# A change to a kernel

A Trainium2 kernel in raw Bass. Each change is traced through the code before it is run; then its result is given, and at the end why.

## The inputs

From the reference program:

~~~python
kernel_name = 'mk_flamingo_gated_d1_seqx_r4_28e059'
~~~

The reference program's inputs, by name, type and shape:

~~~text
x: float32 [16, 256, 512]
ctx_2048: float32 [16, 256, 512]
g_xattn: float32 [1]
g_ffn: float32 [1]
L0_xattn_time_decay: float32 [512]
L0_xattn_time_first: float32 [512]
L0_ffn_router: float32 [512, 8]
L0_ffn_w_up_gate: float32 [8, 512, 704]
L0_ffn_w_down: float32 [8, 352, 512]
L0_ffn_shared_w_up_gate: float32 [512, 2816]
L0_ffn_shared_w_down: float32 [1408, 512]
~~~

## The kernel

This version passes the check below. Parts that the changes do not touch are left out, as marked.

~~~python
from collections import namedtuple
from contextlib import ExitStack
import concourse.bass as bass
from concourse import mybir
F32, F16, U32 = mybir.dt.float32, mybir.dt.float16, mybir.dt.uint32
ALU, ACT, AX = mybir.AluOpType, mybir.ActivationFunctionType, mybir.AxisListType
P = 128
BATCH, STEPS, D = 16, 256, 512
KT = D // P
TILES = BATCH * STEPS // P
UNITS = BATCH
UT = STEPS // P
UN = UT * P
# ... lines 14 to 17 left out
E, TOPK, I, J = 8, 2, 352, 1408
# ... lines 19 to 30 left out
NPOS = NTOK * TOPK // P + E - 1
START = [max(0, NPOS - ET * (E - e)) for e in range(E)]
HOMES = 3
STAGED = 8
LOAD_AHEAD = 4
SECOND = 5
TABLE_AT = 9
SECOND_AT = {2: [0], 3: [1, 2], 4: [3], 5: [4], 6: [5, 6], 7: [7], 8: [8, 9], 9: [10]}
EARLY = 2
EARLY_SLOTS = [(v, m) for v in (12, 13, 14) for m in (0, 5, 7, 10)][:WCH]
EARLY_AT = {slot: q for q, slot in enumerate(EARLY_SLOTS)}
EARLY_LOAD_AT = {((v, m + 1) if m + 1 < JT else (v + 1, 0)): q + 2 for q, (v, m) in enumerate(EARLY_SLOTS) if q + 2 < WCH}
SMALL = 9728
TABS = 6
PSTEPS = 8
PMADE = 10
CMADE = 6 + 6 + 4 + E - 1
HELD = 3
PE_TURNED = 2
SQ = 32
FIRST_HELD = UNITS - HELD
HTILES = HELD * UT
SP_N = 3
LOOP = (1, 6)
FIRST_AT = {
    "stats_x": (-21, -16),
    "norm_k": (-19, -13),
    "turn_k": (-18, -12),
    "exp_k": (-18, -12),
    "factors": (-16, -10),
    "turn_v": (-16, -10),
    "load_v": (-16, -10),
    "den": (-14, -9),
    "num": (-13, -8),
    "divide": (-12, -7),
    "turn_y": (-11, -6),
    "add_y": (-10, -5),
    "norm_x2": (-9, -4),
    "split_x": (-8, -3),
    "logits": (-6, -1),
    "choose": (-6, 1),
# ... lines 72 to 97 stand in the diff
UP_LO_AT = {(-2, 7): [0], (-2, 9): [1], (-1, 2): [2], (-1, 4): [3], (-1, 5): [4], (-1, 9): [5], (-1, 10): [6],
            (0, 0): [7], (0, 2): [8], (0, 4): [9], (0, 5): [10]}
DN_HI_AT = {(0, 5): [0], (0, 6): [1], (0, 7): [2], (0, 9): [3], (0, 10): [4, 5], (1, 0): [6], (1, 1): [7],
            (1, 3): [8], (1, 5): [9], (1, 6): [10]}
DN_LO_AT = {(0, 7): [0], (0, 8): [1], (0, 9): [2], (0, 10): [3], (1, 0): [4, 5], (1, 2): [6, 7], (1, 4): [8],
            (1, 5): [9], (1, 7): [10]}
W_LOAD_AT = {(-2, 6): [4, 5], (-2, 9): [6, 7], (-1, 1): [8], (-1, 2): [9, 10]}
D_LOAD_AT = {(0, 3): range(0, 4), (0, 4): range(4, 8), (0, 5): range(8, JT)}
class Unit(namedtuple("Unit", "n i")):
    @property
    def v(self):
        return 2 * self.n + self.i
    @property
    def par(self):
        return self.i % 2
    @property
    def half(self):
        return self.n + self.i // 2
    @property
    def fixed(self):
        return isinstance(self.n, int)
    def shift(self, d):
        return Unit(self.n, self.i + d)
    def exists(self):
        return not self.fixed or 0 <= self.v < UNITS
    def tile(self, k):
        return UT * self.v + k
class Route(namedtuple("Route", "i base c0 nt at")):
    @property
    def pre(self):
        return self.nt + 2
    @property
    def end(self):
        return self.base + self.pre + 8
def group_route(g):
    return Route(g, 14 * g, GT * g, GT, 0)
LAST = [Route(GROUPS - 1, 14 * (GROUPS - 1), TILES - GT, UT, 0), Route(GROUPS, 14 * (GROUPS - 1) + 12, TILES - UT, UT, UT)]
def turned_by_pe(u):
    return u.fixed and u.v < PE_TURNED
def tiles_at(stage, u, s):
    found = []
    for table, first in ((FIRST_AT, True), (STAGE_AT, False)):
        for k, o in enumerate(table[stage]):
            v = u.shift(-(o // JT))
            if o % JT == s and v.exists() and turned_by_pe(v) == first:
                found.append((v, k))
    return found
def key(u, s):
    return (u.v, s) if u.fixed else None
def build(nc, x, ctx_in, g_x, g_f, t_decay, t_first, router, w_ug, w_dn, s_ug, s_dn, out):
    es = ExitStack()
    with es:
        def sb(name, shape, dt):
            return es.enter_context(nc.sbuf_tensor(name, shape, dt))
        def pb(name, shape):
            return es.enter_context(nc.psum_tensor(name, shape, F32))
        def sem(name):
            return es.enter_context(nc.semaphore(name))
# ... lines 156 to 162 stand in the diff
        HW = JT * 2 * UN
        hreg = sb("hreg", [P, 3 * HW], F16)
        xT = sb("xT", [P, 2, 2, KT, UN], F16)
        srng = sb("srng", [P, 3, UN], F32)
        wkv = sb("wkv", [P, 7700], F32)
        wsp = hreg[:, 2 * HW:2 * HW + 2 * (1024 + 3 * D)].bitcast(F32)
        sU = wreg[:, 0:JT * 2048].rearrange("p (m g h k c) -> p m g h k c", m=JT, g=2, h=2, k=KT)
        sD = wreg[:, JT * 2048:JT * 3072].rearrange("p (j h c) -> p j h c", j=JT, h=2)
        hh = hreg[:, :].rearrange("p (u j h t) -> p u j h t", u=3, j=JT, h=2)
        ust = ([acc[:, (16 + 2 * m) * D:(18 + 2 * m) * D] for m in range(8)] +
               [hreg[:, HW + 2048 * r:HW + 2048 * (r + 1)].bitcast(F32) for r in range(2)] + [wsp[:, 0:1024]])
        ust = [t.rearrange("p (g k c) -> p g k c", g=2, k=KT) for t in ust]
        dst = ([acc[:, (12 + j) * D:(13 + j) * D] for j in range(4)] +
               [acc[:, (8 + j) * D:(9 + j) * D] for j in range(4)] +
               [wsp[:, 1024 + D * j:1024 + D * (j + 1)] for j in range(3)])
        at = [0]
        def carve(words):
            a = wkv[:, at[0]:at[0] + words]
            at[0] += words
            return a
        ctxb = [carve(D) for _ in range(2)]
        kbuf = carve(D)
        ek = carve(D)
        scan_in = carve(2 * KT * SEG).rearrange("p (n k s) -> p n k s", n=2, k=KT)
        scan_out = carve(2 * KT * SEG).rearrange("p (n k s) -> p n k s", n=2, k=KT)
        nd = carve(2 * D).rearrange("p (n k t) -> p n k t", n=2, k=KT)
        y_of_nd = nd[:, 0].rearrange("p k t -> p (k t)")
        decay = carve(KT * SEG).rearrange("p (k s) -> p k s", k=KT)
        xln = [carve(D) for _ in range(2)]
        x16 = [carve(D).bitcast(F16) for _ in range(2)]
        assert at[0] == 7700
        UW = 2 * 2 * KT * I
        EW = UW + IT * 2 * D
        home = acc[:, 0:HOMES * EW // 2].bitcast(F16).rearrange("p (n c) -> p n c", n=HOMES)
        eU = [home[:, n, 0:UW].rearrange("p (g h k c) -> p g h k c", g=2, h=2, k=KT) for n in range(HOMES)]
        eD = [home[:, n, UW:EW].rearrange("p (j h c) -> p j h c", j=IT, h=2) for n in range(HOMES)]
        at[0] = 0
        xg = [xT[:, 0].rearrange("p h k t -> p (h k t)")[:, 2 * D * r:2 * D * (r + 1)] for r in range(2)]
        xg += [carve(D).bitcast(F16) for r in range(2)]
        xgT = carve(4 * KT * P).bitcast(F16).rearrange("p (r h k t) -> p r h k t", r=4, h=2, k=KT)
        ostage = [carve(D) for _ in range(3)]
# ... lines 204 to 219 left out
        assert fr[0] <= FIRST_HELD * UT * D
        wst = [acc[:, 2 * EW // 2 + D * r:2 * EW // 2 + D * (r + 1)] for r in range(2)]
        assert 2 * EW // 2 + 2 * D <= SMALL
# ... lines 223 to 250 left out
        wst += wst + [freed(D) for _ in range(SECOND - 2)]
        assert fr[0] <= HOMES * EW // 2
        sUw = wreg[:, 0:JT * 2048].bitcast(F32)
        wst += [sUw[:, D * r:D * (r + 1)] for r in range(STAGED)]
        sums = sUw[:, STAGED * D:(STAGED + HTILES) * D].rearrange("p (j c) -> p j c", j=HTILES)
# ... lines 256 to 292 left out
        PT = pb("PT", [P, 512])
# ... lines 294 to 299 left out
        x_in = [[sem(f"x_in{p}{k}") for k in range(UT)] for p in range(2)]; v_in = [sem(f"v_in{r}") for r in range(2)]
        bn_done = [sem(f"bn{n}") for n in range(2)]; inv_done = [sem(f"inv{n}") for n in range(2)]
        k_out = sem("k_out"); k_in = sem("k_in"); y_out = sem("y_out"); y_in = sem("y_in")
# ... lines 303 to 306 left out
        rcp_done = sem("rcp_done"); y_done = sem("y_done"); y_turned = sem("y_turned"); x2_done = sem("x2_done")
        xln_ready = sem("xln_ready"); xhi_ready = sem("xhi_ready"); xlo_ready = sem("xlo_ready")
# ... lines 309 to 337 left out
                return []
            return [(n + EARLY, q) for q in range(WCH) if (q // 2 if q < 6 else q - 3) == m]
        ew_in = [sem(f"ew_in{r}") for r in range(2 + SECOND + STAGED)]
        ew_hi = sem("ew_hi"); ew_lo = sem("ew_lo")
        eup_ready = sem("eup_ready"); esilu_done = sem("esilu_done"); eh_ready = sem("eh_ready")
        ehhi_ready = sem("ehhi_ready"); ehlo_ready = sem("ehlo_ready")
        eh_turned = sem("eh_turned"); edown_ready = sem("edown_ready"); ostaged = sem("ostaged")
        rows_added = [sem(f"rows_added{r}") for r in range(2)]; moe_started = sem("moe_started")
        sums_in = sem("sums_in")
        combined = sem("combined"); out_stored = sem("out_stored")
        def acc_tile(c):
            return acc[:, bass.ds(c * D, D)]
        block = es.enter_context(nc.Block())
        x_rows, ctx_rows, out_rows = (t.rearrange("b t d -> (b t) d") for t in (x, ctx_in, out))
        ug_v = s_ug.rearrange("(k p) (g m c) -> p g m k c", p=P, g=2, m=JT)
        dn_v = s_dn.rearrange("(j p) c -> p j c", p=P)
        MOE_PARTS = FIRST_HELD + 1
        EARLY_PARTS = 11
        up_set = [(PU[0], PU[1]), (PU[2], PL)]
        def ring_of(u, m):
            n = JT * u.v + m
            if m >= SP_N:
                return n - SP_N + 1
            if u.fixed and u.v == 0:
                return None
            return JT * (u.v - 1) + max(q for q in range(JT) if q % SP_N == m) + 1
        @block.sync
        def _(sp):
            def wait_alone(s, v):
                sp.wait_ge(s, v)
                sp.sem_inc(sp_waits, 1)
            def load_x(u, k):
                c = u.tile(k)
                sp.dma_start(acc_tile(c), x_rows[bass.ds(c * P, P), :]).then_inc(x_in[u.par][k], 16)
            def load_blocks(buf, rows, landed):
                for q in range(P // SQ):
                    sp.dma_start(buf[q * SQ:(q + 1) * SQ, :].rearrange("p (k b j) -> p k b j", k=KT, j=SQ),
                                 rows.rearrange("(b i) (k q j) -> q i k b j", i=SQ, k=KT, j=SQ)[q]).then_inc(landed, 16)
            def store_k(c):
                wait_alone(k_norm, c + 1)
                sp.dma_start(k_d, kbuf).then_inc(k_out, 16)
# ... lines 379 to 390 stand in the diff
                else:
                    load_blocks(ctxb[r], ctx_rows[bass.ds(c * P, P), :], v_in[r])
            def load_u(m):
                for g in range(2):
                    sp.dma_start(ust[m][:, g], ug_v[:, g, m]).then_inc(wu_in[m], 16)
            def load_d(j):
                sp.dma_start(dst[j], dn_v[:, j]).then_inc(wd_in[j], 16)
            def turn_and_store(u, k):
                c = u.tile(k)
                wait_alone(xlo_ready, c + 1)
                if not (u.fixed and u.v < 2):
                    wait_alone(up_ready, JT * (u.v - 1))
                sp.dma_start_transpose(
                    xT[:, u.par, :, :, k * P:(k + 1) * P].rearrange("p h k t -> p (h k) t"), x16[k]).then_inc(x_turned[k], 16)
                sp.dma_start(xhl_d[bass.ds(c * P, P), :], x16[k]).then_inc(xhl_stored[k], 16)
            def start_sums(u):
                wait_alone(down_added, UT * u.v + UT)
                sp.dma_start(moe_d[bass.ds(u.v * UN, UN), :].rearrange("(j p) d -> p j d", p=P),
                             acc[:, bass.ds(u.v * UT * D, UT * D)].rearrange("p (j d) -> p j d", j=UT)).then_inc(moe_started, 16)
            def load_chunk(e, q):
                w = WCH * e + q
                r = chunk_home(w)[0]
                if e == 0 and w >= 2:
                    sp.wait_ge(ew_lo, w - 1)
                elif e == 1:
                    sp.wait_ge(ew_lo, max(WCH, w - SECOND + 1))
                elif w >= EARLY * WCH + STAGED:
                    sp.wait_ge(ew_lo, w - STAGED + 1)
                if q < 2 * KT:
                    k, g = q // 2, q % 2
                    sp.dma_start(wst[r][:, 0:I], w_ug[e, k * P:(k + 1) * P, g * I:(g + 1) * I]).then_inc(ew_in[r], 16)
                else:
                    j = q - 2 * KT
                    sp.dma_start(wst[r][0:IM[j], :], w_dn[e, j * P:j * P + IM[j], :]).then_inc(ew_in[r], 16)
            def unit(u, first=0):
# ... lines 426 to 435 stand in the diff
                            load_ctx(v.tile(k) + 2, k)
                    for m in W_LOAD_AT.get(key(u, s), ()):
                        load_u(m)
                    for v, k in tiles_at("split_x", u, s):
                        turn_and_store(v, k)
                        if v.shift(2).exists():
                            if u.fixed and u.v in (1, 2):
                                sp.wait_ge(wd_lo, 5 if u.v == 1 and k == 0 else 6 if u.v == 1 else JT)
                                sp.wait_ge(wu_lo, JT)
# ... lines 445 to 452 stand in the diff
                        load_d(j)
                    if key(u, s) == (0, 7):
                        sp.wait_ge(pmade, PMADE)
                        sp.dma_start(moe_d[NTOK - HTILES * P:NTOK + 4 * P, :].rearrange("(p a) (b c) -> p (a b) c", p=P, c=P),
                                     zeros[:, :].unsqueeze(1).to_broadcast([P, (HTILES + 4) * KT, P])).then_inc(moe_started, 16)
            for k in range(UT):
                load_x(Unit(0, 0), k)
                load_ctx(k, k)
            load_u(0)
            for k in range(UT):
                load_x(Unit(0, 1), k)
            for m in range(1, 4):
                load_u(m)
            unit(Unit(0, -2), 1)
            for v in range(-1, 2):
                unit(Unit(0, v))
            with sp.Fori(*LOOP) as n:
                for i in range(2):
                    unit(Unit(n, i))
            for v in range(2 * LOOP[1], UNITS - 1):
                if v == EARLY_SLOTS[0][0]:
                    sp.wait_ge(moe_started, 16 * EARLY_PARTS)
                    for q in range(2):
                        load_chunk(0, q)
                unit(Unit(0, v))
            def turn_slots(t):
                sp.wait_ge(gathered[t % 4], 16 * (t // 4 + 1))
                if t >= 4:
                    wait_alone(eup_ready, t - 3)
                sp.dma_start_transpose(xgT[:, t % 4].rearrange("p h k t -> p (h k) t"), xg[t % 4]).then_inc(xg_turned[t % 4], 16)
            sp.wait_ge(moe_started, 16 * MOE_PARTS)
            for q in range(WCH):
                load_chunk(1, q)
            for t in range(4):
                turn_slots(t)
            sp.wait_ge(up_ready, JT * UNITS)
            for t in range(LOAD_AHEAD):
                for e, q in chunks_at(t):
                    load_chunk(e, q)
            for t in range(NPOS):
                if t + 4 < NPOS:
# ... lines 494 to 496 left out
            for r in range(2):
                sp.wait_ge(rows_added[r], 16 * ((NPOS + 1 - r) // 2))
            held = FIRST_HELD * UN
            sp.dma_start(sums, moe_d[held:NTOK, :].rearrange("(j p) d -> p j d", p=P)).then_inc(sums_in, 16)
            for lo in range(0, held, held // 2):
                sp.dma_start(out_rows[lo:lo + held // 2, :].rearrange("(p a) d -> p (a d)", p=P),
                             moe_d[lo:lo + held // 2, :].rearrange("(p a) d -> p (a d)", p=P)).then_inc(out_stored, 16)
            for c in range(FIRST_HELD * UT, TILES):
                sp.wait_ge(combined, HTILES)
                sp.wait_ge(down_added, c + 1)
                sp.dma_start(out_rows[c * P:(c + 1) * P, :], acc[:, c * D:(c + 1) * D]).then_inc(out_stored, 16)
            sp.wait_ge(out_stored, 16 * (2 + HTILES))
            sp.wait_ge(moe_started, 16 * MOE_PARTS)
            for r in range(2):
                sp.wait_ge(xhl_stored[r], 16 * UNITS)
            sp.wait_ge(slots_sent, 16 * TOPK * TILES)
        @block.gpsimd
        def _(pool):
# ... lines 515 to 539 left out
            def wait_alone(s, v):
                pool.wait_ge(s, v)
                pool.sem_inc(pool_waits, 1)
# ... lines 543 to 552 left out
            def factors(c):
# ... lines 554 to 591 left out
            def unit(u, first=0):
                for s in range(first, JT):
# ... lines 594 to 597 left out
                    for v, k in tiles_at("factors", u, s):
                        factors(v.tile(k))
                    for v, k in tiles_at("den", u, s):
                        add_den(v.tile(k))
                    for v, k in tiles_at("num", u, s):
                        add_num(v.tile(k))
                    for v, k in tiles_at("add_y", u, s):
# ... lines 605 to 611 left out
                    for v, k in tiles_at("stats_x", u, s):
# ... lines 613 to 668 left out
            for r in LAST:
                for t in range(UT):
# ... lines 671 to 703 left out
        def _(act):
# ... lines 705 to 714 left out
            def wait_alone(s, v):
                act.wait_ge(s, v)
                act.sem_inc(act_waits, 1)
# ... lines 718 to 727 left out
            def norm_k(c):
# ... lines 729 to 732 left out
            def exp_k(c):
# ... lines 734 to 736 left out
                act.activation(ek, PT[:, :], ACT.Exp).then_inc(ek_ready, 1)
            def norm_x2(u, k):
                c = u.tile(k)
                if not (u.fixed and u.v == 0):
                    wait_alone(xlo_ready, c - 1)
# ... lines 742 to 744 left out
                act.activation(xln[k], acc_tile(c), ACT.Identity, bias=nmr[:, 1:2], scale=rstd[:, 1:2]).then_inc(xln_ready, 1)
                act.activation(x16[k][:, 0:D], acc_tile(c), ACT.Identity, bias=nmr[:, 1:2],
# ... lines 747 to 762 left out
            def hidden_hi(u, m, buf):
                n = JT * u.v + m
                r = m % SP_N
                if m == 0:
# ... lines 767 to 770 left out
                    elif buf < 2:
                        act.wait_ge(down_ready, UT * (u.v - 1))
# ... lines 773 to 779 left out
            def unit(u, first=0, also=None):
                for s in range(first, JT):
                    for v, k in tiles_at("norm_x2", u, s):
                        norm_x2(v, k)
                    for v, k in tiles_at("norm_k", u, s):
                        norm_k(v.tile(k))
                    for v, k in tiles_at("exp_k", u, s):
                        exp_k(v.tile(k))
# ... lines 788 to 854 left out
        def _(pe):
# ... lines 856 to 859 left out
            def turn_k(u, k):
# ... lines 861 to 866 left out
                turn(PT, kbuf).then_inc(k_turned, 1)
            def turn_v(u, k):
# ... lines 869 to 875 left out
            def turn_y(u, k):
# ... lines 877 to 879 left out
                turn(PT, y_of_nd).then_inc(y_turned, 1)
            def logits(u, k):
# ... lines 882 to 902 left out
            def up_pair(u, m, attend, attend_late):
                n = JT * u.v + m
                r = m % SP_N
                if m == 0:
                    for k in range(UT):
# ... lines 908 to 922 left out
                                           start=(kt == 0 and a + b == 0), stop=(kt == KT - 1 and a == 1))
                            done += 1
                mm.then_inc(up_ready, 1)
            def turn_table():
                pe.wait_ge(slots_back, 16)
                pe.wait_ge(v_used, TILES)
                pe.wait_ge(psteps, PSTEPS + 2)
                pe.matmul(PR[:, 0:NPOS], tokt[:, :, 0], Pm, start=True, stop=False)
                pe.matmul(PR[:, 0:NPOS], lane, spare, start=False, stop=False)
                pe.matmul(PR[:, 0:NPOS], ones, spare_at, start=False, stop=True).then_inc(slots_turned, 1)
                pe.matmul(PR[:, NPOS:2 * NPOS], tokt[:, :, 1], Pm, start=True, stop=True).then_inc(slots_turned, 1)
            def count_all():
                r = LAST[1]
                pe.wait_ge(rsteps, r.base + r.pre + 2)
                pe.matmul(PL[0:E * ET, 0:E], pref[:, 1, 0:E * ET], ohx[:, 0, :], start=True, stop=True).then_inc(counts_ready, 1)
            def place_homes():
                pe.wait_ge(psteps, PSTEPS)
                pe.matmul(PL[0:1, E:E + NPOS], home_of, Pm, start=True, stop=True).then_inc(homes_turned, 1)
                pe.matmul(PL[0:1, E + NPOS:E + 2 * NPOS], one, Pm, start=True, stop=True).then_inc(homes_turned, 1)
            def down_block(u, j):
                if u.fixed and u.v == 0:
                    pe.wait_ge(wd_lo, j + 1)
                elif j == 0:
                    pe.wait_ge(down_added, UT * u.v)
                pe.wait_ge(hlo_ready, JT * u.v + j + 1)
                for t in range(UT):
                    for a, b in ((0, 0), (0, 1), (1, 0)):
                        mm = pe.matmul(PD[t][:, :], hh[:, u.par, j, a, t * P:(t + 1) * P], sD[:, j, b, :],
                                       start=(j == 0 and a + b == 0), stop=(j == JT - 1 and a == 1))
                    if j == JT - 1:
                        mm.then_inc(down_ready, 1)
            def unit(u, first=0):
                for s in range(first, JT):
                    for v, k in tiles_at("turn_k", u, s):
                        if turned_by_pe(v):
                            turn_k(v, k)
                    def attend():
                        for v, k in tiles_at("turn_v", u, s):
                            if turned_by_pe(v):
                                turn_v(v, k)
# ... lines 963 to 969 stand in the diff
                            if u.v == UNITS - 1 and s == 5:
                                place_homes()
                        elif u.par == 1 and s == 8 and not (u.fixed and u.v < 0):
                            positions(group_route(u.half), UT * u.v + 3)
                    def attend_late():
                        for v, k in tiles_at("turn_y", u, s):
                            if turned_by_pe(v):
                                turn_y(v, k)
                    if u.fixed and u.v < 0:
                        attend()
                        attend_late()
                    else:
                        if u.fixed and u.v == UNITS - 1 and s == TABLE_AT:
                            turn_table()
                        up_pair(u, s, attend, attend_late)
                    if s > 0 and not (u.fixed and not 1 <= u.v <= FIRST_HELD):
                        down_block(u.shift(-1), s - 1)
                        if s == JT - 1:
                            down_block(u.shift(-1), s)
            pe.wait_ge(pmade, PMADE)
            pe.wait_ge(tab_in, 32)
            pe.transpose(PR[:, 0:2 * KT], tab_rows, ident[0:2 * KT, 0:2 * KT]).then_inc(tab_turned, 1)
            unit(Unit(0, -2), 1)
            for v in range(-1, 2):
                unit(Unit(0, v))
            with pe.Fori(*LOOP) as n:
                for i in range(2):
                    unit(Unit(n, i))
            for v in range(2 * LOOP[1], UNITS):
                unit(Unit(0, v))
            def home_at(t):
                return pe.value_load(homes[0:1, t:t + 1], min_val=0, max_val=HOMES - 1)
            def weights(h, lo, rows, cols):
                return home[0:rows, bass.ds(h, 1), lo:lo + cols].rearrange("p n c -> p (n c)")
            def expert_up(t, h, between):
                for e in range(E):
                    if START[e] == t:
                        pe.wait_ge(ew_lo, WCH * (e + 1))
                pe.wait_ge(xg_turned[t % 4], 16 * (t // 4 + 1))
                if t >= 2:
# ... lines 1010 to 1028 left out
            def expert_down(t, h):
# ... lines 1030 to 1032 left out
                for m in range(IT):
                    M = IM[m]
                    for a, b in ((0, 0), (0, 1), (1, 0)):
                        mm = pe.matmul(PD[t % 2][:, :], ehT[0:M, t % 2, a, m * P:(m + 1) * P],
                                       weights(h, UW + (m * 2 + b) * D, M, D),
                                       start=(m == 0 and a + b == 0), stop=(m == IT - 1 and a == 1))
                mm.then_inc(edown_ready, 1)
            def held_down(u, t):
                PX = (PD, (PT, PR))[u % 2][t]
                if u == UNITS - 1:
                    pe.wait_ge(down_added, UT * (u - 2) + t + 1)
# ... lines 1044 to 1053 left out
            pe.wait_ge(down_added, FIRST_HELD * UT)
# ... lines 1055 to 1066 left out
            for u in range(FIRST_HELD + 1, UNITS):
                if u % 2 == 0:
                    pe.wait_ge(ostaged, NPOS)
                for t in range(UT):
                    held_down(u, t)
        @block.vector
        def _(dve):
            def wait_alone(s, v):
                dve.wait_ge(s, v)
                dve.sem_inc(dve_waits, 1)
            def decay_table():
                dve.wait_ge(exps, 2)
                dve.tensor_copy(decay[:, :, 3:SEG], decay[:, :, 2].unsqueeze(2).to_broadcast([P, KT, SEG - 3])).then_inc(tabs, 1)
                dve.tensor_copy(decay[:, :, 1], decay[:, :, 2]).then_inc(tabs, 1)
                dve.memset(decay[:, :, 0], 0.0).then_inc(tabs, 1)
                dve.memset(lt[:, :], 0.0).then_inc(tabs, 1)
                dve.memset(topv[:, :], 0.0).then_inc(tabs, 1)
                dve.wait_ge(tabs, TABS - 1)
            def gate_table():
                dve.wait_ge(exps, 4)
                dve.tensor_scalar(gates[:, 0:1], gates[:, 3:4], 1.0 / (WS * HS), None, ALU.mult).then_inc(tabs, 1)
                dve.wait_ge(rhi, 1)
                dve.scalar_tensor_tensor(out=rt_w[:, 1], in0=rt_f[:, :, :], scalar=WS, in1=rt_w[:, 0],
                                         op0=ALU.mult, op1=ALU.subtract).then_inc(rlo, 1)
                dve.wait_ge(tabs, TABS)
            dve.wait_ge(tab_turned, 1)
            dve.tensor_scalar(e12[:, 1, :], PR[:, 0:KT], 0.0, None, ALU.min).then_inc(consts, 1)
            dve.tensor_scalar(e12[:, 0, :], PR[:, 0:KT], 0.0, -1.0, ALU.max, ALU.mult).then_inc(consts, 1)
            def stats(c, n):
                if not (isinstance(c, int) and c == 0):
                    wait_alone(inv_done[n], 3 * c)
                dve.bn_stats(bn[:, n, :], acc_tile(c)).then_inc(bn_done[n], 1)
                wait_alone(bn_done[n], 2 * c + 1)
                dve.bn_aggr(mv[:, n, :], bn[:, n, :]).then_inc(bn_done[n], 1)
            def stats_x(u, k):
                wait_alone(x_in[u.par][k], 16 * (u.half + 1))
                stats(u.tile(k), 0)
            def den(u, k):
                c = u.tile(k)
                v = PR[:, :].rearrange("p (k t) -> p k t", k=KT)
                dve.wait_ge(k2_ready, c + 1)
                if k == 0:
                    dve.memset(scan_in[:, :, :, 0], 0.0).then_inc(carried, 1)
                    dve.memset(nd[:, 1, :, 0], 1.0).then_inc(nd_ready, 1)
                else:
                    dve.wait_ge(scanned, c)
                    dve.tensor_copy(scan_in[:, :, :, 0], scan_out[:, :, :, P]).then_inc(carried, 1)
# ... lines 1114 to 1121 stand in the diff
                    dve.wait_ge(summed, c)
                dve.tensor_tensor_scan(scan_out[:, 1].rearrange("p k s -> p (k s)"), decay.rearrange("p k s -> p (k s)"),
                                       scan_in[:, 1].rearrange("p k s -> p (k s)"), 0.0, ALU.mult, ALU.add).then_inc(scanned_d, 1)
            def turn_v(u, k):
                c = u.tile(k)
                dve.wait_ge(v_used, c)
                dve.wait_ge(v_in[k], 64 * (u.v + 1) - 48 * PE_TURNED)
                dve.transpose(PR[:, :], ctxb[k]).then_inc(v_turned, 1)
            def turn_k(c):
                wait_alone(k_in, 64 * (c + 1 - UT * PE_TURNED))
                dve.wait_ge(x2_done, c - 1)
                dve.transpose(PT[:, :], kbuf).then_inc(k_turned, 1)
            def turn_y(u, k):
                c = u.tile(k)
                wait_alone(y_in, 64 * (c + 1 - UT * PE_TURNED))
                if u.fixed and u.v == UNITS - 1 and k == 1:
# ... lines 1138 to 1144 stand in the diff
                dve.tensor_tensor(scan_in[:, 0, :, 1:SEG], v, scan_in[:, 1, :, 1:SEG], ALU.mult).then_inc(v_used, 1)
                dve.wait_ge(v_used, c + 1)
                dve.tensor_tensor_scan(scan_out[:, 0].rearrange("p k s -> p (k s)"), decay.rearrange("p k s -> p (k s)"),
                                       scan_in[:, 0].rearrange("p k s -> p (k s)"), 0.0, ALU.mult, ALU.add).then_inc(scanned, 1)
            def divide(c):
                wait_alone(summed_d, c + 1)
                dve.reciprocal(nd[:, 1], nd[:, 1]).then_inc(rcp_done, 1)
                dve.wait_ge(rcp_done, c + 1)
                dve.wait_ge(summed, c + 1)
                dve.tensor_tensor(nd[:, 0], nd[:, 0], nd[:, 1], ALU.mult).then_inc(y_done, 1)
            def add_y(c):
                dve.wait_ge(y_turned, c + 1)
                dve.scalar_tensor_tensor(out=acc_tile(c), in0=PT[:, :], scalar=gates[:, 2:3], in1=acc_tile(c),
                                         op0=ALU.mult, op1=ALU.add).then_inc(x2_done, 1)
                wait_alone(x2_done, c + 1)
                stats(c, 1)
            def split_x(u, k):
                c = u.tile(k)
                dve.wait_ge(xln_ready, c + 1)
                dve.wait_ge(xhi_ready, c + 1)
                dve.tensor_tensor(x16[k][:, D:2 * D], xln[k], x16[k][:, 0:D], ALU.subtract).then_inc(xlo_ready, 1)
            def choose_experts(c):
                dve.wait_ge(logits_ready, c + 1)
                dve.tensor_reduce(lt[:, :], PL[:, 0:2 * E].rearrange("p (n e) -> p e n", n=2), AX.X, ALU.add).then_inc(logits_taken, 1)
                wait_alone(logits_taken, c + 1)
                dve.max(top8[:, :], lt[:, :]).then_inc(top_steps, 1)
                wait_alone(top_steps, 4 * c + 1)
                dve.max_index(top8i[:, :], top8[:, :], lt[:, :]).then_inc(top_steps, 1)
                dve.wait_ge(top_steps, 4 * c + 2)
                dve.tensor_copy(topv[:, bass.ds(2 * c, 2)], top8[:, 0:2]).then_inc(top_steps, 1)
                dve.tensor_copy(topi[:, bass.ds(2 * c, 2)], top8i[:, 0:2]).then_inc(top_steps, 1)
            def hidden(u, m):
                n = JT * u.v + m
                r = m % SP_N
                dve.wait_ge(silu_done, n + 1)
                dve.scalar_tensor_tensor(out=srng[:, r, :], in0=PU[r][:, UN:2 * UN], scalar=HS / WS, in1=srng[:, r, :],
                                         op0=ALU.mult, op1=ALU.mult).then_inc(h_ready, 1)
            def hidden_lo(u, m, buf):
                n = JT * u.v + m
                r = m % SP_N
                dve.wait_ge(hlo_ready, n)
# ... lines 1186 to 1282 left out
            def unit(u, first=0, also=None):
                for s in range(first, JT):
                    if not (u.fixed and u.v < 0):
                        w = u if s > 0 else u.shift(-1)
                        if w.exists():
                            hidden(w, (s - 1) % JT)
                        if u.fixed and u.v == UNITS - 1 and s >= 2:
                            hidden_lo(u, s - 2, 2)
                    if s == 0 and not (u.fixed and not 2 <= u.v < FIRST_HELD + 2):
                        for t in range(UT):
                            add_down(UT * (u.v - 2) + t, t, PD)
                    for v, k in tiles_at("turn_y", u, s):
                        if not turned_by_pe(v):
                            turn_y(v, k)
                    for v, k in tiles_at("add_y", u, s):
                        add_y(v.tile(k))
                    for v, k in tiles_at("choose", u, s):
                        if k == 1 and not (u.fixed and u.v == UNITS - 1):
                            choose_experts(v.tile(k))
                    if u.fixed and u.v == UNITS - 1 and s == 0:
                        choose_experts(TILES - 1)
                    for v, k in tiles_at("stats_x", u, s):
                        stats_x(v, k)
                    for v, k in tiles_at("split_x", u, s):
                        split_x(v, k)
                    for v, k in tiles_at("turn_k", u, s):
                        if not turned_by_pe(v):
                            turn_k(v.tile(k))
                    for v, k in tiles_at("divide", u, s):
                        divide(v.tile(k))
                    for v, k in tiles_at("den", u, s):
                        if v.fixed and v.v == 0 and k == 0:
                            decay_table()
                        den(v, k)
                    for v, k in tiles_at("num", u, s):
                        num(v, k)
                        if v.fixed and v.v == 0 and k == 0:
                            gate_table()
                    for v, k in tiles_at("turn_v", u, s):
                        if not turned_by_pe(v):
                            turn_v(v, k)
                    for v, k in tiles_at("choose", u, s):
                        if k == 0:
                            choose_experts(v.tile(k))
# ... lines 1327 to 1333 stand in the diff
                        if u.v == UNITS - 1 and s == 10:
                            place_drains()
                        if u.v == UNITS - 1 and s == 6:
                            place_experts()
# ... lines 1338 to 1344 stand in the diff
                            if u.fixed and u.v == UNITS - 3:
# ... lines 1346 to 1354 stand in the diff
            unit(Unit(0, -2), 1)
            for v in range(-1, 2):
                unit(Unit(0, v))
            with dve.Fori(*LOOP) as n:
                for i in range(2):
                    unit(Unit(n, i))
            def weights_lo(e, q):
                w = WCH * e + q
                r = chunk_home(w)[0]
                dve.wait_ge(ew_hi, w + 1)
                if q < 2 * KT:
                    hi, lo = (eU[e % HOMES][:, q % 2, a, q // 2] for a in range(2))
                    dve.scalar_tensor_tensor(out=lo, in0=wst[r][:, 0:I], scalar=WS, in1=hi,
                                             op0=ALU.mult, op1=ALU.subtract).then_inc(ew_lo, 1)
                else:
                    j = q - 2 * KT
                    hi, lo = (eD[e % HOMES][0:IM[j], j, a] for a in range(2))
                    dve.scalar_tensor_tensor(out=lo, in0=wst[r][0:IM[j], :], scalar=WS, in1=hi,
                                             op0=ALU.mult, op1=ALU.subtract).then_inc(ew_lo, 1)
            def early_lo(v, m):
                if (v, m) in EARLY_AT:
                    weights_lo(0, EARLY_AT[v, m])
            for v in range(2 * LOOP[1], UNITS - 1):
                unit(Unit(0, v), 0, lambda m: early_lo(v, m))
            def second_lo(m):
                for q in SECOND_AT.get(m, ()):
                    weights_lo(1, q)
            unit(Unit(0, UNITS - 1), 0, second_lo)
            end = Unit(0, UNITS - 1)
            hidden(end, JT - 1)
            hidden_lo(end, JT - 2, 2)
            hidden_lo(end, JT - 1, 2)
            def expert_hidden(t):
                dve.wait_ge(esilu_done, t + 1)
                dve.scalar_tensor_tensor(out=eh[:, t % 2, 0:I], in0=up_set[t % 2][1][:, 0:I], scalar=HS / WS,
                                         in1=eh[:, t % 2, 0:I], op0=ALU.mult, op1=ALU.mult).then_inc(eh_ready, 1)
            def expert_lo(t):
                dve.wait_ge(ehhi_ready, t + 1)
                dve.tensor_tensor(ehT[:, t % 2, 1, :], PR[:, 0:IT * P], ehT[:, t % 2, 0, :], ALU.subtract).then_inc(ehlo_ready, 1)
            for t in range(NPOS + 1):
                if t == 2:
                    add_down(FIRST_HELD * UT, 0, (PT, PR))
# ... lines 1397 to 1401 left out
            add_down(FIRST_HELD * UT + 1, 1, (PT, PR))
            wait_alone(down_added, FIRST_HELD * UT + 2)
            dve.wait_ge(sums_in, 16)
            for t in range(HTILES):
                c = FIRST_HELD * UT + t
                dve.tensor_tensor(acc_tile(c), sums[:, t], acc_tile(c), ALU.add).then_inc(combined, 1)
            dve.wait_ge(combined, HTILES)
            for c in range(FIRST_HELD * UT + 2, TILES):
                add_down(c, c % UT, (PD, (PT, PR))[c // UT % 2])
_INS = ["x", "ctx_2048", "g_xattn", "g_ffn", "L0_xattn_time_decay", "L0_xattn_time_first", "L0_ffn_router",
        "L0_ffn_w_up_gate", "L0_ffn_w_down", "L0_ffn_shared_w_up_gate", "L0_ffn_shared_w_down"]
def kernel(**inputs):
# ... lines 1414 to 1418 left out
    for name in _INS:
        a = np.ascontiguousarray(inputs[name])
        arrays[f"in_{name}"] = a
        args.append(nc.dram_tensor(f"in_{name}", a.shape, mybir.dt.from_np(a.dtype), kind="ExternalInput").ap())
    args.append(nc.dram_tensor("out_0", (BATCH, STEPS, D), F32, kind="ExternalOutput").ap())
    build(nc, *args)
    return run(nc, [arrays], core_ids=[0]).results[0]["out_0"]
~~~

## The check

Each version is built for the chip and then run in the instruction-level simulator with its race detector on. The run must end, and the outputs must be finite and agree with the reference within bounds. A version can fail by a data race, a semaphore race, a deadlock, NaN or inf, wrong values, a read of memory that it has not written, or a refusal by the build. The simulator fills memory that was never written with NaN and refuses most reads of bytes that still belong to an earlier tile.

## Change 1, to the kernel above

~~~diff
--- before.py
+++ after.py
@@ -72,26 +72,26 @@
     "store_k": (), "load_k": (), "store_y": (), "load_y": (),
 }
 STAGE_AT = {
-    "stats_x": (-24, -19),
-    "norm_k": (-23, -17),
-    "store_k": (-23, -17),
-    "load_k": (-22, -16),
-    "turn_k": (-19, -13),
-    "exp_k": (-18, -12),
-    "factors": (-18, -12),
-    "turn_v": (-18, -12),
-    "load_v": (-17, -11),
-    "den": (-16, -11),
-    "num": (-15, -10),
-    "divide": (-14, -9),
-    "store_y": (-14, -9),
-    "load_y": (-13, -8),
-    "turn_y": (-11, -5),
-    "add_y": (-10, -5),
-    "norm_x2": (-9, -4),
-    "split_x": (-8, -3),
-    "logits": (-6, -1),
-    "choose": (-6, 4),
+    "stats_x": (-24, -20),
+    "norm_k": (-23, -19),
+    "store_k": (-23, -19),
+    "load_k": (-22, -18),
+    "turn_k": (-19, -16),
+    "exp_k": (-18, -14),
+    "factors": (-17, -13),
+    "turn_v": (-18, -13),
+    "load_v": (-17, -10),
+    "den": (-16, -12),
+    "num": (-15, -11),
+    "divide": (-14, -10),
+    "store_y": (-13, -9),
+    "load_y": (-12, -8),
+    "turn_y": (-9, -6),
+    "add_y": (-9, -6),
+    "norm_x2": (-7, -4),
+    "split_x": (-6, -3),
+    "logits": (-4, -1),
+    "choose": (-4, 3),
 }
 UP_HI_AT = {(-2, 5): [0], (-2, 7): [1], (-2, 8): [2], (-2, 10): [3], (-1, 1): [4], (-1, 4): [5], (-1, 5): [6],
             (-1, 6): [7], (-1, 9): [8], (-1, 10): [9], (0, 1): [10]}
@@ -156,7 +156,7 @@
         xhl_d = nc.dram_tensor("xhl_d", (NTOK, 2 * D), F16, kind="Internal").ap()
         moe_d = nc.dram_tensor("moe_d", (NTOK + 4 * P, D), F32, kind="Internal").ap()
         k_d = nc.dram_tensor("k_d", (P, D), F32, kind="Internal").ap()
-        y_d = nc.dram_tensor("y_d", (P, D), F32, kind="Internal").ap()
+        y_d = nc.dram_tensor("y_d", (UT, P, D), F32, kind="Internal").ap()
         slot_d = nc.dram_tensor("slot_d", (TRASH + TOPK * NTOK, 2), F32, kind="Internal").ap()
         acc = sb("acc", [P, TILES * D], F32)
         wreg = sb("wreg", [P, JT * 3 * 1024], F16)
@@ -379,12 +379,14 @@
             def load_k(c):
                 wait_alone(k_out, 16 * (c + 1 - UT * PE_TURNED))
                 load_blocks(kbuf, k_d, k_in)
-            def store_y(c):
+            def store_y(c, k):
                 wait_alone(y_done, c + 1)
-                sp.dma_start(y_d, y_of_nd).then_inc(y_out, 16)
-            def load_y(c):
+                wait_alone(y_turned, c - 1)
+                sp.dma_start(y_d[k], y_of_nd).then_inc(y_out, 16)
+            def load_y(c, k):
+                wait_alone(xlo_ready, c - 1)
                 wait_alone(y_out, 16 * (c + 1 - UT * PE_TURNED))
-                load_blocks(y_of_nd, y_d, y_in)
+                load_blocks(xln[k], y_d[k], y_in)
             def load_ctx(c, r):
                 if isinstance(c, int) and c < UT * PE_TURNED:
                     sp.dma_start(ctxb[r], ctx_rows[bass.ds(c * P, P), :]).then_inc(v_in[r], 16)
@@ -426,10 +428,12 @@
                 for s in range(first, JT):
                     if s == 1 and not (u.fixed and not 2 <= u.v < FIRST_HELD + 2):
                         start_sums(u.shift(-2))
+                    for v, k in tiles_at("store_y", u, s):
+                        store_y(v.tile(k), k)
                     for v, k in tiles_at("load_k", u, s):
                         load_k(v.tile(k))
                     for v, k in tiles_at("load_y", u, s):
-                        load_y(v.tile(k))
+                        load_y(v.tile(k), k)
                     for v, k in tiles_at("load_v", u, s):
                         if v.shift(1).exists():
                             wait_alone(v_turned, v.tile(k) + 1)
@@ -445,8 +449,6 @@
                             load_x(v.shift(2), k)
                     for v, k in tiles_at("store_k", u, s):
                         store_k(v.tile(k))
-                    for v, k in tiles_at("store_y", u, s):
-                        store_y(v.tile(k))
                     if key(u, s) in EARLY_LOAD_AT:
                         load_chunk(0, EARLY_LOAD_AT[key(u, s)])
                     for j in D_LOAD_AT.get(key(u, s), ()):
@@ -963,7 +965,7 @@
                         for v, k in tiles_at("logits", u, s):
                             logits(v, k)
                         if u.fixed and u.v >= UNITS - 2:
-                            if s == (7 if u.v == UNITS - 2 else 1):
+                            if s == (8 if u.v == UNITS - 2 else 1):
                                 positions(LAST[u.par], TILES - 1 + u.par)
                             if u.v == UNITS - 1 and s == 3:
                                 count_all()
@@ -1114,8 +1116,11 @@
                     dve.sem_inc(nd_ready, 1)
                 dve.wait_ge(v_turned, c + 1)
                 dve.wait_ge(nd_ready, c + 1)
-                if not (u.fixed and u.v == 0 and k == 0):
-                    dve.wait_ge(y_turned, c)
+                if u.fixed and u.v <= PE_TURNED and not (u.v == PE_TURNED and k > 0):
+                    if c > 0:
+                        dve.wait_ge(y_turned, c)
+                else:
+                    wait_alone(y_out, 16 * (c - UT * PE_TURNED))
                 dve.tensor_tensor(nd[:, 0], v, nd[:, 1], ALU.mult).then_inc(d_used, 1)
                 dve.wait_ge(carried, c + 1)
                 if not (u.fixed and u.v == 0 and k == 0):
@@ -1138,7 +1143,7 @@
                     dve.wait_ge(x2_done, c)
                 else:
                     dve.wait_ge(ek_ready, c + 2)
-                dve.transpose(PT[:, :], y_of_nd).then_inc(y_turned, 1)
+                dve.transpose(PT[:, :], xln[k]).then_inc(y_turned, 1)
             def num(u, k):
                 c = u.tile(k)
                 v = PR[:, :].rearrange("p (k t) -> p k t", k=KT)
@@ -1327,7 +1332,7 @@
                     if u.fixed and u.v >= UNITS - 2:
                         if s == (5 if u.v == UNITS - 2 else 0):
                             route_choices(LAST[u.par])
-                        if s == (8 if u.v == UNITS - 2 else 1):
+                        if s == (9 if u.v == UNITS - 2 else 1):
                             route_slots(LAST[u.par])
                         if u.v == UNITS - 1 and s == 4:
                             place_tiles()
@@ -1338,7 +1343,7 @@
                         if u.v == UNITS - 1 and s == 9:
                             slot_indices()
                     elif u.par == 1 and not (u.fixed and u.v < 0):
-                        if s == 7:
+                        if s == 4:
                             route_choices(group_route(u.half))
                         if s == 9:
                             take_positions(group_route(u.half))
@@ -1346,9 +1351,9 @@
                                 count_slots(group_route(u.half))
                                 address_slots(group_route(u.half))
                     elif not (u.fixed and u.v < 2):
-                        if s == 5:
+                        if s == 3:
                             count_slots(group_route(u.half - 1))
-                        if s == 7:
+                        if s == 4:
                             address_slots(group_route(u.half - 1))
                     if also is not None:
                         also(s)
~~~

### Trace

1. The diff, hunk by hunk.
 - STAGE_AT: new stage offsets for tiles with v >= PE_TURNED = 2, on all engines.
 - `y_d` becomes (UT, P, D): one DRAM slot per k.
 - `store_y(c, k)`: adds a wait on `y_turned`, writes `y_d[k]`, raises `y_out` by 16.
 - `load_y(c, k)`: adds a wait on `xlo_ready`. Its destination moves from `y_of_nd` to `xln[k]`; it still raises `y_in`.
 - SP `unit`: `store_y` moves from late in the stage to before `load_k`.
 - PE `positions`: s 7 to 8 in unit 14.
 - DVE `den`: the wait before writing `nd[:, 0]` becomes `y_out` for the later tiles.
 - DVE `turn_y`: reads `xln[k]`.
 - Routing: `route_slots` 8 to 9, `route_choices` 7 to 4, `count_slots` 5 to 3, `address_slots` 7 to 4.

2. Constants: JT = 1408/128 = 11, UT = 2, UNITS = 16. Tile c = 2v + k. The first tile on the DMA path is c = 4. In stage numbers modulo 11, store_y falls at 9 (k=0) and 2 (k=1), load_y at 10 and 3, divide at 8 and 1, and turn_y at 2 and 5.

3. `y_d[k]` reuse: may store_y(c) overwrite a slot that load_y(c-2) still reads? It waits `wait_alone(y_turned, c - 1)`, so tiles 0..c-2 are turned. turn_y(c-2) itself waited on `y_in`. For c = 6, y_turned >= 5 includes tile 4. If the `y_in` waits are sound, the slot is free.

4. `nd[:, 0]` reuse: den(5) takes the else branch and waits `y_out` >= 16*(5-4) = 16, so store_y(4) has finished reading `nd`. den(4) is the exempted case (v == PE_TURNED, k = 0) and waits y_turned >= 4, the last PE-turned tile. In the loop u.fixed is false, so tile 8 waits 64, that is four stores (4..7). This closes. It also puts store c before divide(c+1) and store c+1, so `y_out` never has two stores in flight.

5. `xln[k]` as landing buffer: its earlier reader is split_x(c-2), which raises `xlo_ready`. load_y(c) waits xlo_ready >= c-1, so tiles 0..c-2 are split. For c = 4 the wait is 3, covering tile 2, the last user of xln[0]. The next writer is norm_x2(c), whose accumulator data needs add_y(c), after turn_y(c) on DVE. The bytes read by turn_y are written by load_blocks in four 32-partition pieces covering 128. The buffer is [P, D] float32, as `y_of_nd` was. `dve.transpose` keeps one SBUF input and PT as output, so the operand stays legal.

6. PT order: turn_y k0 at -9, the next unit's turn_k k0 at -8, its exp at -7, turn_y k1 at -6, the next turn_k k1 at -5, its exp at -3. turn_y waits `ek_ready, c + 2`; for k=1 that is the next unit's k0 exp at -7, before -6. turn_k waits x2_done >= c-1, covered by add_y at -9 and -6. No cycle appears here.

7. kbuf and PR: turn_k k0 at -19, norm_k k1 at -19, load_k k1 at -18, turn_k k1 at -16. `turn_v` waits `v_used, c`; num k0 at -15 comes before turn_v k1 at -13. The order holds. The waits inside norm_k and exp_k are left out.

8. `y_in`: can the loads of two tiles be in flight together? There is one semaphore, and each load_blocks gives it 4 x 16 = 64. turn_y(c) waits `64 * (c + 1 - UT * PE_TURNED)`: 64 for c = 4, 128 for c = 5. In the old code load_y(5) wanted y_out of tile 5, hence divide(5), hence den(5), and den(5) waited y_turned >= 5. Turn 4 had therefore consumed `y_in` before load 5. The diff removes that wait.

9. The new path for c = 4 and 5. SP issues load_y(4) at -12 of unit 2. DVE runs den(5) at -12 (waits store 4 only), num(5) at -11, divide(5) at -10 and only then turn_y(4) at -9. So `y_done` reaches 6 with no `y_in` wait passed. SP at -9: store_y(5) waits y_done >= 6 and y_turned >= 4, which is tiles 0..3 and not tile 4. SP at -8: load_y(5) waits xlo_ready >= 4, tiles 0..3, and y_out >= 32, the two stores. None of these says that load_y(4) has landed.

10. Could another SP wait between order it? Stages 10 to 3 on SP hold store_k, load_k (k_out), load_v (v_turned, set by turn_v k1 at -13) and start_sums (add_down at s = 0). split_x sits at 5 and 8. All come from DVE points before turn_y(4) at s = 2, or from the ACT normalisation chain and k stores. DVE's divide(5) waits on Pool's `summed_d` and `summed`; the Pool bodies are left out, but Pool's add_den and add_num stages (-12, -11) precede its add_y stage. No printed line waits on `y_in` except turn_y.

11. Consequence: four DMAs of tile 4 and four of tile 5 can be outstanding on `y_in`. turn_y(4)'s wait for 64 can be met partly by tile 5's pieces, with part of xln[0] not yet landed. Issue order on SP does not save it: the Trainium skill's DMA page says that completion is not FIFO per issuing engine, and that two DMAs in flight sharing one semaphore can satisfy an earlier threshold early. The neighbours `v_in[k]` and `x_in[par][k]` are split per slot; `y_in` is not. The same pattern recurs each unit, for instance tiles 8 and 9.

12. Between units: load_y(6) follows store_y(6), which waits y_turned >= 5, tile 4 only. But load_y(6) also needs xlo_ready >= 5, tile 4's split at -6. Tile 5's turn at -6 precedes split_x on DVE at that stage, so this pair is ordered. The fault is the k=0 / k=1 pair.

13. Routing: choose k1 at stage 3 precedes route_choices at 4; unit 14 keeps route_choices at 5, then positions at 8 and route_slots at 9. The counts are unchanged and the order is consistent in the printed lines; their bodies are left out.

14. Weighing: the space, the `nd` and `xln` lifetimes and the PT order close. The unsplit `y_in` has two tiles' increments unordered before turn_y(c), for every even c from 4. A matching data race on xln[0] is its result, but the ambiguous wait comes first. Forecast: a semaphore race on `y_in`. The doubt is whether some left-out wait orders the two loads.

Verdict before the run: it fails with a semaphore race (chance of passing: 30 in 100).

### Result

The version passed the check. It also gave the right result on a Trainium2 chip.

## Why change 1 passed

A near version failed with a data race:

~~~text
RaceCondition: Single-core race (core 0)
WRITE(y_d) without proper synchronization with prior op READ(y_d) that updates y_in to 1680, but this WRITE only waited on y_in >= 1664. Both are SDMA packets (numbered per (queue, engine) ring, over the whole run, in the order their producers registered them): prior is packets on HWDGE queue of SP (qSPDynamicHW) engines 0,1,2,3,4,5,6,7,8,9,10,11,12,13,14,15 (#534 on engine 0); current is packets on HWDGE queue of SP (qSPDynamicHW) engines 0,1,2,3,4,5,6,7,8,9,10,11,12,13,14,15 (#541 on engine 0): the two DMAs spray these bytes over their engines differently (or the simulator does not know whic [cut]
[cut]
~~~

From that version to this one:

~~~diff
--- before.py
+++ after.py
@@ -157,5 +157,5 @@
         moe_d = nc.dram_tensor("moe_d", (NTOK + 4 * P, D), F32, kind="Internal").ap()
         k_d = nc.dram_tensor("k_d", (P, D), F32, kind="Internal").ap()
-        y_d = nc.dram_tensor("y_d", (P, D), F32, kind="Internal").ap()
+        y_d = nc.dram_tensor("y_d", (UT, P, D), F32, kind="Internal").ap()
         slot_d = nc.dram_tensor("slot_d", (TRASH + TOPK * NTOK, 2), F32, kind="Internal").ap()
         acc = sb("acc", [P, TILES * D], F32)
@@ -380,11 +380,12 @@
                 wait_alone(k_out, 16 * (c + 1 - UT * PE_TURNED))
                 load_blocks(kbuf, k_d, k_in)
-            def store_y(c):
+            def store_y(c, k):
                 wait_alone(y_done, c + 1)
-                sp.dma_start(y_d, y_of_nd).then_inc(y_out, 16)
+                wait_alone(y_turned, c - 1)
+                sp.dma_start(y_d[k], y_of_nd).then_inc(y_out, 16)
             def load_y(c, k):
                 wait_alone(xlo_ready, c - 1)
                 wait_alone(y_out, 16 * (c + 1 - UT * PE_TURNED))
-                load_blocks(xln[k], y_d, y_in)
+                load_blocks(xln[k], y_d[k], y_in)
             def load_ctx(c, r):
                 if isinstance(c, int) and c < UT * PE_TURNED:
@@ -429,5 +430,5 @@
                         start_sums(u.shift(-2))
                     for v, k in tiles_at("store_y", u, s):
-                        store_y(v.tile(k))
+                        store_y(v.tile(k), k)
                     for v, k in tiles_at("load_k", u, s):
                         load_k(v.tile(k))
~~~

The easiest place to break is the reuse of the DRAM buffer. In the near version there was one `y_d`, and `store_y` waited only on `y_done`. Its message has a write that knew `y_in` >= 1664 = 64*26, so loads through tile 29. The unordered read raises `y_in` to 1680, which is the first piece of tile 30's load. The writer is therefore tile 31's store, the only write of `y_d` after load 30: `divide` for k=1 (-10) precedes `turn_y` for k=0 (-9), so `y_done` says nothing of load 30.

Here tile 31 writes `y_d[1]`, last read by load 29. `wait_alone(y_turned, c - 1)` is then 30, so tiles 0 to 29 are turned, and `turn_y` of 29 waited for its load.

The shared `y_in` also holds. `load_y(c + 1)` waits on `y_out` for store c+1, which SP issued after load c. The Trainium skill's DMA page says a semaphore increment is a strongly ordered write that lands after every earlier write from that SDMA engine. The store spans 128 partitions, hence 16 engines, and the message lists engines 0 to 15. So its full 16 puts load c's data and increments first, and two tiles' loads never overlap. That rule comes from the skill page; that the detector credits it is likely.

The trace in hindsight. Step 9 went wrong. It read `wait_alone(y_out, 16 * (c + 1 - UT * PE_TURNED))` as covering "the two stores" and concluded that nothing says load 4 has landed. But store 5 is issued after load 4 on SP, and its 16 increments, one per engine, land after that engine's earlier writes. Load 5 cannot start until then.

Step 11 cited the warnings about non-FIFO completion and shared semaphores from the DMA page but not the strongly ordered write beside them. The non-FIFO warning is illustrated by a later DMA on one engine; this store uses all 16. Step 10 likewise named the `k_out` wait in `load_k` but dismissed it: while tiles remain, tile 6's k store follows load 4 and is waited for before store 5. That likely explains why the near version's race names tile 30, where no k stores remain.

Step 11's overlap of the two loads, the last sentence of step 12 and step 14's "unordered" are therefore false. Step 12's ordering of loads 5 and 6 holds. Step 3 correctly closed the `y_d` reuse that broke the near version.

To carry over. When loads share one semaphore, check whether the later load waits for the full count of a 16-engine DMA issued after the earlier load on the same queue; such a wait orders the writes and increments of an earlier 16-engine load, but a store itself issued without that wait still needs its own protection against the load's reads where the two DMAs spray the shared bytes over their engines differently.
